# A change to a kernel

A Trainium2 kernel in Tile for eight cores. Each change is traced through the code before it is run; then its result is given, and at the end why.

## The inputs

From the reference program:

~~~python
kernel_name = 'mk_macaron_d1_jaxref_r8_55cd96'
~~~

The reference program's inputs, by name, type and shape, before any split over the cores:

~~~text
L0_attn_x: bfloat16 [8, 512, 128]
L0_attn_w_qkv: bfloat16 [3072, 128]
L0_attn_w_fproj: bfloat16 [64, 32]
L0_attn_b_fproj: bfloat16 [64]
L0_attn_w_out: bfloat16 [128, 1024]
L0_attn_b_out: bfloat16 [128]
L0_ffn_gate_w: bfloat16 [8, 128]
L0_ffn_we_gate: bfloat16 [8, 128, 128]
L0_ffn_we_up: bfloat16 [8, 128, 128]
L0_ffn_we_down: bfloat16 [8, 128, 128]
L0_ffn_ws_gate: bfloat16 [256, 128]
L0_ffn_ws_up: bfloat16 [256, 128]
L0_ffn_ws_down: bfloat16 [128, 256]
~~~

## The kernel

This version passes the check below.

~~~python
import math
from contextlib import ExitStack
import numpy as np
import concourse.bass as bass
import concourse.tile as tile
from concourse import mybir
FP32 = mybir.dt.float32
BF16 = mybir.dt.bfloat16
FP16 = mybir.dt.float16
ACT = mybir.ActivationFunctionType
ALU = mybir.AluOpType
AX = mybir.AxisListType
ENG = mybir.EngineType
T = 4
H = 16
E = 8
CAP = math.ceil(1.25 * 4096 * 2 / 8)
def input_shard_spec():
    eight = ("core_a", "core_b", "hbm")
    return {
        "L0_attn_x": (eight, None, None),
        "L0_attn_w_qkv": (eight, None),
        "L0_attn_w_out": (None, eight),
    }
def _tables():
    n, d = 512, 64
    freqs = np.float32(10000.0) ** (-np.arange(0, d, 2, dtype=np.float32) / np.float32(d))
    pos = np.arange(n, dtype=np.float32)
    ang = (pos[:, None] * freqs).astype(np.float32)
    sin = np.repeat(np.sin(ang), 2, axis=-1)
    cos = np.repeat(np.cos(ang), 2, axis=-1)
    ff = np.arange(1, 17, dtype=np.float32)
    pf = (pos[:, None] * ff).astype(np.float32)
    four = np.concatenate([np.sin(pf), np.cos(pf)], axis=-1)
    perm = np.array([4 * (j % 128) + j // 128 for j in range(n)])
    cosT = np.tile(cos[perm].T, (2, 1))
    sinT = np.tile(sin[perm].T, (2, 1))
    fourT = np.concatenate([four[perm].T, np.ones((1, n))], axis=0)
    return cosT.astype(np.float16), sinT.astype(np.float16), fourT.astype(np.float16)
def kernel(tc, ins, outs):
    nc = tc.nc
    out = outs[0]
    import ml_dtypes
    x = ins["L0_attn_x"]
    groups = [list(range(8))]
    cosT, sinT, fourT = _tables()
    ident_np = np.eye(128)
    cst_np = np.concatenate([ident_np, np.ones((128, 128))], axis=1).astype(ml_dtypes.bfloat16)
    tri_np = np.concatenate([np.triu(np.ones((128, 128)), 1), ident_np, np.ones((128, 128))], axis=1)
    lt_np = np.zeros((64, 128), np.float16)
    for c in range(8):
        lt_np[8 * c : 8 * c + c] = 1.0
    cst_d = nc.inline_tensor(cst_np, "cst")
    tri_d = nc.inline_tensor(tri_np.astype(np.float16), "tri")
    id32_d = nc.inline_tensor(ident_np.astype(np.float32), "id32")
    rope_d = nc.inline_tensor(np.concatenate([cosT, sinT], axis=1), "rope")
    four_d = nc.inline_tensor(fourT, "four")
    lt_d = nc.inline_tensor(lt_np, "ltm")
    pid = nc.sync.partition_id()
    with ExitStack() as st:
        cp = st.enter_context(tc.tile_pool(name="const", bufs=1))
        wp = st.enter_context(tc.tile_pool(name="work", bufs=2))
        ps = st.enter_context(tc.tile_pool(name="ps", bufs=2, space=bass.MemoryType.PSUM))
        st.enter_context(
            tc.manual_schedule(engines={ENG.PE, ENG.Activation, ENG.DVE, ENG.Pool, ENG.SP})
        )
        def bankA(shape, dt=FP32, name="a"):
            return ps.tile(shape, dt, tag="A", name=name)
        def bankB(shape, dt=FP32, name="b"):
            return ps.tile(shape, dt, tag="B", name=name)
        def bankC(shape, dt=FP32, name="c"):
            return ps.tile(shape, dt, tag="C", name=name)
        mm = nc.tensor.matmul
        warm = cp.tile([128, 512], BF16, name="warm")
        nc.gpsimd.memset(warm[:], 0.0)
        xb = cp.tile([128, T, 128], BF16, name="xb")
        nc.sync.dma_start(out=xb[:], in_=x[0, :, :].rearrange("(p t) d -> p t d", t=T))
        gw = cp.tile([8, 128], BF16, name="gw")
        nc.scalar.dma_start(out=gw[:], in_=ins["L0_ffn_gate_w"][:, :])
        nc.scalar.preload_act_table_set("natural_log_exp_and_others")
        cst = cp.tile([128, 256], BF16, name="cst_sb")
        nc.sync.dma_start(out=cst[:], in_=cst_d[:, :])
        ident, ones = cst[:, 0:128], cst[:, 128:256]
        def load_rows(name, n, eng):
            t = cp.tile([128, n, 128], BF16, name="raw_" + name)
            src = ins["L0_ffn_" + name]
            ap = src[:, :] if len(src.shape) == 2 else src[:, :, :].rearrange("e i h -> (e i) h")
            eng.dma_start(out=t[:], in_=ap.rearrange("(p n) h -> p n h", n=n))
            return t
        r_wsg = load_rows("ws_gate", 2, nc.sync)
        r_wsu = load_rows("ws_up", 2, nc.scalar)
        r_weg = load_rows("we_gate", 8, nc.sync)
        id32 = cp.tile([128, 128], FP32, name="id32_sb")
        nc.scalar.dma_start(out=id32[:], in_=id32_d[:, :])
        r_weu = load_rows("we_up", 8, nc.sync)
        r_qkv = cp.tile([128, 3, 128], BF16, name="raw_qkv")
        nc.sync.dma_start(out=r_qkv[:], in_=ins["L0_attn_w_qkv"][:, :].rearrange("(n p) h -> p n h", p=128))
        r_wo = cp.tile([128, 128], BF16, name="raw_wo")
        nc.sync.dma_start(out=r_wo[:], in_=ins["L0_attn_w_out"][:, :])
        r_wed = load_rows("we_down", 8, nc.sync)
        tri = cp.tile([128, 384], FP16, name="tri_sb")
        nc.sync.dma_start(out=tri[:], in_=tri_d[:, :])
        tris, ident16, ones16 = (tri[:, i * 128 : (i + 1) * 128] for i in range(3))
        r_wsd = cp.tile([128, 256], BF16, name="raw_wsd")
        nc.sync.dma_start(out=r_wsd[:], in_=ins["L0_ffn_ws_down"][:, :])
        ltc = cp.tile([8, 128], FP16, name="ltc")
        nc.sync.dma_start(out=ltc[:], in_=lt_d[bass.ds(pid * 8, 8), :])
        rope = cp.tile([128, 1024], FP16, name="rope_sb")
        nc.sync.dma_start(out=rope[:], in_=rope_d[:, :])
        four = cp.tile([33, 512], FP16, name="four_sb")
        nc.sync.dma_start(out=four[:], in_=four_d[:, :])
        wf = cp.tile([128, 33], BF16, name="wf")
        for k in range(2):
            nc.sync.dma_start(out=wf[k * 64 : (k + 1) * 64, 0:32], in_=ins["L0_attn_w_fproj"][:, :])
            nc.sync.dma_start(out=wf[k * 64 : (k + 1) * 64, 32:33], in_=ins["L0_attn_b_fproj"][:].unsqueeze(1))
        bo = cp.tile([1, 128], BF16, name="bo")
        nc.sync.dma_start(out=bo[:], in_=ins["L0_attn_b_out"][:].unsqueeze(0))
        V = cp.tile([128, T, H, 65], BF16, name="V")
        nc.gpsimd.memset(V[:, :, :, 64:65], 1.0)
        eps = cp.tile([128, 1], FP32, name="eps")
        nc.gpsimd.memset(eps[:], 1e-5)
        def pe_warm(n):
            pw = bankB([128, 512], name="pw")
            for _ in range(n):
                mm(pw[:], warm[:, 0:128], warm[:], start=True, stop=True)
        def rsqrt(dst, var):
            n = var.shape[-1]
            ve = wp.tile([128, n], FP32, tag="ve%d" % n, bufs=4, name="ve")
            nc.scalar.activation(ve[:], var, ACT.Ln, bias=eps[:])
            nc.scalar.activation(dst, ve[:], ACT.Exp, scale=-0.5)
        class LnRouter:
            def __init__(self, srcs, name):
                self.srcs = srcs
                mv = self.mv = wp.tile([128, T, 2], FP32, tag="mv", name="mv")
                s6 = wp.tile([128, T, 6], FP32, tag="s6r", name="s6r")
                for t in range(T):
                    nc.vector.bn_stats(s6[:, t, :], srcs[t])
                for t in range(T):
                    nc.vector.bn_aggr(mv[:, t, :], s6[:, t, :])
                self.rstd = wp.tile([128, T], FP32, tag="rstd", name="rstd")
                rsqrt(self.rstd[:], mv[:, :, 1])
                self.xn = [wp.tile([128, 128], FP32, tag="xn%d" % t, name="xn") for t in range(T)]
                self.x16 = cp.tile([128, 512], FP16, name="x16_" + name)
                self.xlo = cp.tile([128, 512], FP16, name="xlo_" + name)
                self.pt = {}
            def bias(self):
                self.nb = wp.tile([128, T], FP32, tag="nb", name="nb")
                nc.vector.scalar_tensor_tensor(self.nb[:], self.mv[:, :, 0], -1.0, self.rstd[:], ALU.mult, ALU.mult)
            def norm(self, t, act=False):
                if act:
                    nc.scalar.activation(
                        self.xn[t][:], self.srcs[t], ACT.Identity, scale=self.rstd[:, t : t + 1], bias=self.nb[:, t : t + 1]
                    )
                else:
                    nc.vector.tensor_scalar(
                        self.xn[t][:], self.srcs[t], self.mv[:, t, 0:1], self.rstd[:, t : t + 1], ALU.subtract, ALU.mult
                    )
            def turn(self, k):
                pt = self.pt[k] = bankC([128, 2, 128], name="ptx")
                for j in range(2):
                    nc.tensor.transpose(pt[:, j, :], self.xn[2 * k + j][:], id32[:])
            def high(self, k, act=False):
                sl = slice(k * 256, (k + 1) * 256)
                flat = self.pt[k][:].rearrange("p t d -> p (t d)")
                (nc.scalar.copy if act else nc.vector.tensor_copy)(self.x16[:, sl], flat)
            def low(self, k):
                sl = slice(k * 256, (k + 1) * 256)
                flat = self.pt[k][:].rearrange("p t d -> p (t d)")
                nc.vector.tensor_tensor(self.xlo[:, sl], flat, self.x16[:, sl], ALU.subtract)
        class W:
            pass
        w = W()
        class Router:
            def __init__(self, x16, xlo, name):
                self.name = name
                pl = self.pl = bankC([128, T, 8], name="pl")
                for t in range(T):
                    sl = slice(t * 128, (t + 1) * 128)
                    mm(pl[:, t, :], x16[:, sl], w.gate[:], start=True, stop=False)
                    mm(pl[:, t, :], xlo[:, sl], w.gate[:], start=False, stop=True)
            def choose(self):
                lg = self.lg = wp.tile([128, T, 8], FP32, tag="lg", name="lg")
                nc.vector.tensor_copy(lg[:], self.pl[:])
                mx = self.mx = wp.tile([128, T, 8], FP32, tag="mx", name="mx")
                for t in range(T):
                    nc.vector.max(mx[:, t, :], lg[:, t, :])
                mask = self.mask = wp.tile([128, T, 8], FP16, tag="mask", name="mask")
                nc.vector.tensor_tensor(mask[:], lg[:], mx[:, :, 1:2].to_broadcast([128, T, 8]), ALU.is_ge)
                pre = self.pre = wp.tile([128, T + 1, 8], FP16, tag="pre", name="pre")
                with nc.allow_low_precision("small integers"):
                    nc.vector.reduce_sum(pre[:, T, :], mask[:].rearrange("p t e -> p e t"), axis=AX.X)
                nc.gpsimd.memset(pre[:, 0, :], 0.0)
            def count(self):
                self.pc = bankC([1, 8], name="pc")
                mm(self.pc[:], ones16[:, 0:1], self.pre[:, T, :], start=True, stop=True)
            def share(self):
                mine = cp.tile([1, 8], FP16, name="mine_" + self.name)
                nc.vector.tensor_copy(mine[:], self.pc[:])
                every = self.every = cp.tile([8, 8], FP16, name="every_" + self.name)
                with tc.collective(replica_groups=groups, shared_outs=[every[:]], sems=1) as cc:
                    (recv,) = cc.sems
                    cc.remote_dma_broadcast_einops(every[:], mine[:], remote_sem=recv, repeat="R p f -> S (R p) f")
                    cc.wait_inc(recv, 16, acquire=[every[:]])
            def prefix(self):
                for t in range(T - 1):
                    nc.gpsimd.tensor_tensor(self.pre[:, t + 1, :], self.pre[:, t, :], self.mask[:, t, :], ALU.add)
            def weights(self):
                s12 = wp.tile([128, T, 1], FP32, tag="s12", name="s12")
                nc.vector.tensor_tensor(s12[:], self.mx[:, :, 0:1], self.mx[:, :, 1:2], ALU.add)
                z = wp.tile([128, T, 8], FP32, tag="z", name="z")
                nc.vector.scalar_tensor_tensor(
                    z[:], self.lg[:], 2.0, s12[:].to_broadcast([128, T, 8]), ALU.mult, ALU.subtract
                )
                th = self.th = wp.tile([128, T, 8], FP32, tag="th", name="th")
                nc.scalar.activation(th[:], z[:], ACT.Tanh, scale=0.5)
            def weights2(self):
                w2 = wp.tile([128, T, 8], FP32, tag="w2", name="w2")
                nc.gpsimd.tensor_scalar(w2[:], self.th[:], 0.5, 0.5, ALU.mult, ALU.add)
                self.comb = wp.tile([128, T, 8], FP32, tag="comb", name="comb")
                nc.gpsimd.tensor_tensor(self.comb[:], w2[:], self.mask[:], ALU.mult)
            def positions(self):
                pp = self.pp = bankC([128, T, 8], name="pp")
                bc = lambda a, n: a.unsqueeze(1).to_broadcast([n, T, 8])
                mm(pp[:], tris, bc(self.pre[:, T, :], 128), start=True, stop=False)
                mm(pp[:], ident16, self.pre[:, 0:T, :], start=False, stop=False)
                mm(pp[:], ltc[:], bc(self.every[:], 8), start=False, stop=True)
                self.ck = wp.tile([128, T, 8], FP32, tag="ck", name="ck")
                nc.vector.scalar_tensor_tensor(self.ck[:], pp[:], float(CAP), self.comb[:], ALU.is_lt, ALU.mult)
        gl = {}
        def glu_mm(j, x16):
            if j < 4 or j % 2 == 0:
                gu = bankA([128, 2, 512], name="gu")
                pg, pu = gu[:, 0, :], gu[:, 1, :]
            else:
                pg, pu = bankB([128, 512], name="pg")[:], bankC([128, 512], name="pu")[:]
            wg = w.sg[:, j, :] if j < 2 else w.eg[:, j - 2, :]
            wu = w.su[:, j, :] if j < 2 else w.eu[:, j - 2, :]
            mm(pg, wg, x16[:], start=True, stop=True)
            mm(pu, wu, x16[:], start=True, stop=True)
            gl[j] = (pg, pu)
        def glu_silu(j, pool=False):
            pg, pu = gl[j]
            sg = wp.tile([128, 512], FP16, tag="sg", bufs=4, name="sg")
            nc.scalar.activation(sg[:], pg, ACT.Silu)
            if pool:
                u = wp.tile([128, 512], FP16, tag="u", name="u")
                nc.scalar.copy(u[:], pu)
                pu = u[:]
            gl[j] = (sg, pu)
        def glu_h(j, hs, pool=False):
            sg, pu = gl[j]
            h = wp.tile([128, 512], FP16, tag="h%d" % j, bufs=1, name="h")
            (nc.gpsimd if pool else nc.vector).tensor_tensor(h[:], pu, sg[:], ALU.mult)
            hs[j] = h
        def glu(j, x16, hs, pool=False):
            glu_mm(j, x16)
            glu_silu(j, pool)
            glu_h(j, hs, pool)
        def down_mm(t, hs):
            sl = slice(t * 128, (t + 1) * 128)
            eo = bankA([128, 8, 128], name="eo")
            for e in range(8):
                mm(eo[:, e, :], hs[2 + e][:, sl], w.ed[:, e, :], start=True, stop=True)
            return eo
        def down_scale(t, eo, ck, act):
            sc = [wp.tile([128, 4, 128], FP16, tag="sc%d" % k, name="sc") for k in range(2)]
            for k in range(2):
                if k == 1 and act:
                    for e in range(4):
                        nc.scalar.mul(sc[1][:, e, :], eo[:, 4 + e, :], ck[:, t, 4 + e : 5 + e])
                else:
                    sl = slice(4 * k, 4 * k + 4)
                    nc.vector.tensor_tensor(
                        sc[k][:], eo[:, sl, :], ck[:, t, sl].unsqueeze(2).to_broadcast([128, 4, 128]), ALU.mult
                    )
            return sc
        def down_shared(t, hs, resid):
            sl = slice(t * 128, (t + 1) * 128)
            py = bankC([128, 128], name="py")
            for j in range(2):
                mm(py[:], hs[j][:, sl], w.sd[:, j, :], start=(j == 0), stop=False)
            if resid is not None:
                mm(py[:], ident, resid, start=False, stop=False)
            return py
        def down_acc(py, sc):
            for e in range(8):
                mm(py[:], ident, sc[e // 4][:, e % 4, :], start=False, stop=(e == 7))
        pe_warm(7)
        pg = bankC([128, 8], BF16, name="pg")
        nc.tensor.transpose(pg[:], gw[:], ident[0:8, 0:8])
        w.gate = cp.tile([128, 8], BF16, name="T_gate")
        w.sg = cp.tile([128, 2, 128], BF16, name="T_sg")
        w.su = cp.tile([128, 2, 128], BF16, name="T_su")
        w.sd = cp.tile([128, 2, 128], BF16, name="T_sd")
        w.eg = cp.tile([128, 8, 128], BF16, name="T_eg")
        w.eu = cp.tile([128, 8, 128], BF16, name="T_eu")
        w.ed = cp.tile([128, 8, 128], BF16, name="T_ed")
        def t_shared():
            pt = bankB([128, 4, 128], BF16, name="pt")
            for j in range(2):
                nc.tensor.transpose(pt[:, j, :], r_wsg[:, j, :], ident)
            for j in range(2):
                nc.tensor.transpose(pt[:, 2 + j, :], r_wsu[:, j, :], ident)
            return pt
        def t_expert(raw, dst):
            pt = bankB([128, 8, 128], BF16, name="pt")
            for j in range(8):
                nc.tensor.transpose(pt[:, j, :], raw[:, j, :], ident)
            dv = dst[:].rearrange("h e (q j) -> h j e q", j=8)
            sv = pt[:].rearrange("h j (e q) -> h j e q", q=16)
            return [(dv[:, :, 4 * k : 4 * k + 4, :], sv[:, :, 4 * k : 4 * k + 4, :]) for k in range(2)]
        def t_down():
            pt = bankB([128, 8, 128], BF16, name="pt")
            for j in range(8):
                nc.tensor.transpose(pt[:, j, :], r_wed[:, j, :], ident)
            dv = w.ed[:].rearrange("m e (q j) -> m j e q", j=8)
            sv = pt[:].rearrange("m j (e q) -> m j e q", q=16)
            nc.scalar.mul(dv, sv, 0.5)
        def t_down_shared():
            pt = bankB([128, 2, 128], BF16, name="pt")
            for j in range(2):
                nc.tensor.transpose(pt[:, j, :], r_wsd[:].rearrange("p (q j) -> p j q", j=2)[:, j, :], ident)
            nc.vector.tensor_scalar(w.sd[:], pt[:], 0.5, None, ALU.mult)
        wmine = cp.tile([128, 6, 128], BF16, name="wmine")
        womine = cp.tile([128, 128], BF16, name="womine")
        wall = cp.tile([128, 8, 6, 128], BF16, name="wall")
        wo = cp.tile([128, 8, 128], BF16, name="wo")
        def t_attn():
            pt = bankB([128, 4, 128], BF16, name="pt")
            for j in range(3):
                nc.tensor.transpose(pt[:, j, :], r_qkv[:, j, :], ident)
            nc.tensor.transpose(pt[:, 3, :], r_wo[:], ident)
            nc.vector.tensor_copy(wmine[:, 0:3, :], pt[:, 0:3, :])
            nc.vector.tensor_copy(womine[:], pt[:, 3, :])
            rv = wmine[:, 3:6, :].rearrange("p c (h i) -> p c h i", h=2)
            sv = wmine[:, 0:3, :].rearrange("p c (h i two) -> p c h i two", h=2, two=2)
            nc.gpsimd.tensor_scalar(rv[:, :, :, 0:32], sv[:, :, :, :, 1], -1.0, 0.0, ALU.mult, ALU.add)
            nc.gpsimd.tensor_copy(rv[:, :, :, 32:64], sv[:, :, :, :, 0])
        def share_attn():
            with tc.collective(replica_groups=groups, shared_outs=[wall[:]], sems=1) as cc:
                (recv,) = cc.sems
                cc.remote_dma_broadcast_einops(
                    wall[:].rearrange("p r c d -> p r (c d)"), wmine[:].rearrange("p c d -> p (c d)"),
                    remote_sem=recv, repeat="R p f -> S p R f",
                )
                cc.wait_inc(recv, 16, acquire=[wall[:]])
        def share_wo():
            with tc.collective(replica_groups=groups, shared_outs=[wo[:]], sems=1) as cc:
                (recv,) = cc.sems
                cc.remote_dma_broadcast_einops(wo[:], womine[:], remote_sem=recv, repeat="R p f -> S p R f")
                cc.wait_inc(recv, 16, acquire=[wo[:]])
        def block(g):
            return wall[:, g // 3, g % 3, :]
        def rblock(g):
            return wall[:, g // 3, 3 + g % 3, :]
        pts = t_shared()
        l0 = LnRouter([xb[:, t, :] for t in range(T)], "f1")
        nc.scalar.copy(w.gate[:], pg[:])
        nc.scalar.preload_act_table(ACT.Silu)
        l0.norm(0)
        l0.norm(1)
        nc.vector.tensor_copy(w.sg[:], pts[:, 0:2, :])
        nc.vector.tensor_copy(w.su[:], pts[:, 2:4, :])
        l0.norm(2)
        l0.norm(3)
        l0.turn(0)
        l0.turn(1)
        l0.high(0)
        l0.high(1, True)
        l0.low(0)
        l0.low(1)
        x16, xlo = l0.x16, l0.xlo
        eg = t_expert(r_weg, w.eg)
        nc.scalar.copy(*eg[0])
        hs = {}
        glu_mm(0, x16)
        eu = t_expert(r_weu, w.eu)
        nc.vector.tensor_copy(*eu[0])
        r1 = Router(x16, xlo, "f1")
        glu_mm(1, x16)
        glu_silu(0)
        r1.choose()
        r1.count()
        glu_silu(1)
        nc.scalar.copy(*eg[1])
        glu_h(0, hs)
        r1.share()
        glu_mm(2, x16)
        glu_silu(2)
        glu_h(1, hs)
        nc.vector.tensor_copy(*eu[1])
        glu_mm(3, x16)
        glu_silu(3)
        glu_h(2, hs)
        t_attn()
        share_attn()
        glu_mm(4, x16)
        glu_silu(4, True)
        glu_h(3, hs)
        r1.weights()
        glu_h(4, hs, True)
        glu_mm(5, x16)
        glu_silu(5)
        glu_h(5, hs)
        t_down()
        r1.prefix()
        r1.weights2()
        glu_mm(6, x16)
        glu_silu(6)
        glu_h(6, hs)
        t_down_shared()
        share_wo()
        glu_mm(7, x16)
        glu_silu(7, True)
        glu_h(7, hs, True)
        r1.positions()
        glu_mm(8, x16)
        glu_silu(8)
        glu_h(8, hs)
        pf = bankB([33, 128], BF16, name="pf")
        nc.tensor.transpose(pf[:], wf[:], ident)
        wfT = cp.tile([33, 128], BF16, name="wfT")
        nc.scalar.copy(wfT[:], pf[:])
        glu_mm(9, x16)
        glu_silu(9)
        glu_h(9, hs)
        nc.scalar.preload_act_table_set("natural_log_exp_and_others")
        fenc = cp.tile([128, 512], FP16, name="fenc")
        x1 = cp.tile([128, T, 128], FP32, name="x1")
        xa = cp.tile([128, T, 128], FP16, name="xa")
        xaT = cp.tile([128, 512], FP16, name="xaT")
        mv1 = cp.tile([128, T, 2], FP32, name="mv1")
        rstd1 = cp.tile([128, T], FP32, name="rstd1")
        def ln1_a(t, py):
            nc.scalar.copy(x1[:, t, :], py[:])
            s6 = wp.tile([128, 6], FP32, tag="s6", bufs=4, name="s6")
            nc.vector.bn_stats(s6[:], x1[:, t, :])
            nc.vector.bn_aggr(mv1[:, t, :], s6[:])
        def ln1_b(t, n):
            rsqrt(rstd1[:, t : t + n], mv1[:, t : t + n, 1])
            for k in range(t, t + n):
                nc.vector.tensor_scalar(
                    xa[:, k, :], x1[:, k, :], mv1[:, k, 0:1], rstd1[:, k : k + 1], ALU.subtract, ALU.mult
                )
        def ln1_c(t):
            pt = bankB([128, 128], FP16, name="ptn")
            nc.tensor.transpose(pt[:], xa[:, t, :], ident16)
            nc.scalar.copy(xaT[:, t * 128 : (t + 1) * 128], pt[:])
        pvs = {}
        def proj_v(t):
            pv = pvs[t] = bankA([128, 2, 512], name="pv")
            for k in range(2):
                for b in range(4):
                    mm(pv[:, k, b * 128 : (b + 1) * 128], xaT[:, t * 128 : (t + 1) * 128], block(16 + 4 * k + b), start=True, stop=True)
        def copy_v(t):
            nc.scalar.copy(V[:, t, :, 0:64], pvs[t][:].rearrange("p k (h d) -> p (k h) d", d=64))
        ck = r1.ck
        eo0 = down_mm(0, hs)
        eo1 = down_mm(1, hs)
        sc0 = down_scale(0, eo0, ck, False)
        py0 = down_shared(0, hs, xb[:, 0, :])
        down_acc(py0, sc0)
        sc1 = down_scale(1, eo1, ck, True)
        eo2 = down_mm(2, hs)
        py1 = down_shared(1, hs, xb[:, 1, :])
        down_acc(py1, sc1)
        sc2 = down_scale(2, eo2, ck, False)
        ln1_a(0, py0)
        eo3 = down_mm(3, hs)
        py2 = down_shared(2, hs, xb[:, 2, :])
        down_acc(py2, sc2)
        ln1_a(1, py1)
        sc3 = down_scale(3, eo3, ck, True)
        ln1_b(0, 2)
        ln1_a(2, py2)
        ln1_c(0)
        ln1_c(1)
        ln1_b(2, 1)
        py3 = down_shared(3, hs, xb[:, 3, :])
        down_acc(py3, sc3)
        ln1_a(3, py3)
        ln1_b(3, 1)
        proj_v(0)
        pfe = bankC([128, 512], name="pfe")
        mm(pfe[:], wfT[:], four[:], start=True, stop=True)
        ln1_c(2)
        ln1_c(3)
        nc.vector.tensor_copy(fenc[:], pfe[:])
        attnT = cp.tile([128, 8, 512], FP16, name="attnT")
        recs = cp.tile([128, H, T], FP32, name="recs")
        rot = {}
        def proj_mm(c, which):
            g = c + (8 if which == 0 else 0)
            p1 = bankB([128, 512], name="p1")
            mm(p1[:], block(g), xaT[:], start=True, stop=True)
            p2 = bankB([128, 512], name="p2")
            mm(p2[:], rblock(g), xaT[:], start=True, stop=True)
            return p1, p2
        def rope_mul(p, k):
            t = wp.tile([128, 512], FP16, tag="t%d" % k, bufs=3, name="t")
            nc.vector.tensor_tensor(t[:], p[k][:], rope[:, 512 * k : 512 * k + 512], ALU.mult)
            return t
        def proj(c, which):
            p = proj_mm(c, which)
            return rope_mul(p, 0), rope_mul(p, 1)
        def rope_f(tt, eng):
            t1f = wp.tile([128, 512], FP16, tag="t1f", bufs=3, name="t1f")
            eng.tensor_tensor(t1f[:], tt[0][:], fenc[:], ALU.add)
            return t1f, tt[1]
        def rope_add(c, which, tt, eng):
            r = wp.tile([128, 512], FP16, tag="r%d" % which, bufs=3, name="r")
            eng.tensor_tensor(r[:], tt[0][:], tt[1][:], ALU.add)
            rot[c, which] = r
        Ps = {}
        def scores(c, kt):
            S = bankA([128, 2, 512], name="S")
            kr, qr = rot[c, 0], rot[c, 1]
            for h2 in range(2):
                rows = slice(h2 * 64, (h2 + 1) * 64)
                mm(S[:, h2, :], kr[rows, kt * 128 : (kt + 1) * 128], qr[rows, :], start=True, stop=True)
            if kt == 0:
                Ps[c] = wp.tile([128, T, 2, 512], BF16, tag="P", name="P")
            return S
        def expo(c, kt, S):
            nc.scalar.activation(Ps[c][:, kt, :, :], S[:], ACT.Exp, scale=0.125)
        aos = {}
        pos = {}
        def pv(c, h2, kts=range(T)):
            hh = 2 * c + h2
            if 0 in kts:
                pos[c, h2] = bankC([128, T, 65], name="po")
            po = pos[c, h2]
            for kt in kts:
                for qt in range(T):
                    mm(
                        po[:, qt, :], Ps[c][:, kt, h2, qt * 128 : (qt + 1) * 128], V[:, kt, hh, :],
                        start=(kt == 0 and qt == 0), stop=(kt == T - 1), skip_group_check=True,
                    )
        def recip(c, h2):
            nc.vector.reciprocal(recs[:, 2 * c + h2, :], pos[c, h2][:, :, 64])
        def norm(c, h2):
            if h2 == 0:
                aos[c] = wp.tile([128, T, 128], FP16, tag="ao", name="ao")
            nc.vector.tensor_tensor(
                aos[c][:, :, h2 * 64 : (h2 + 1) * 64], pos[c, h2][:, :, 0:64],
                recs[:, 2 * c + h2, :].unsqueeze(2).to_broadcast([128, T, 64]), ALU.mult,
            )
        backs = {}
        def back_T(c):
            pt = (bankC if c < 6 else bankA)([128, T, 128], FP16, name="pt")
            for t in range(T):
                nc.tensor.transpose(pt[:, t, :], aos[c][:, t, :], ident16)
            backs[c] = pt
        def back_copy(c):
            nc.vector.tensor_copy(attnT[:, c, :], backs[c][:].rearrange("p t d -> p (t d)"))
        pyo = []
        def oproj(k, stop=False):
            for t in range(T):
                mm(
                    pyo[t // 2][:, t % 2, :], attnT[:, k, t * 128 : (t + 1) * 128], wo[:, k, :],
                    start=False, stop=stop, skip_group_check=True,
                )
        tk = proj(0, 0)
        copy_v(0)
        tk = rope_f(tk, nc.gpsimd)
        proj_v(1)
        copy_v(1)
        tq = proj(0, 1)
        rope_add(0, 0, tk, nc.vector)
        tq = rope_f(tq, nc.vector)
        rope_add(0, 1, tq, nc.vector)
        proj_v(2)
        copy_v(2)
        tk = proj(1, 0)
        proj_v(3)
        copy_v(3)
        S = scores(0, 0)
        tk = rope_f(tk, nc.gpsimd)
        rope_add(1, 0, tk, nc.gpsimd)
        for c in range(8):
            expo(c, 0, S)
            S = scores(c, 1)
            expo(c, 1, S)
            if c == 0:
                tq = proj(1, 1)
                tq = rope_f(tq, nc.gpsimd)
            else:
                if c > 1:
                    back_T(c - 2)
                pv(c - 1, 0)
                recip(c - 1, 0)
                if c > 1:
                    back_copy(c - 2)
                norm(c - 1, 0)
            if c == 7:
                pyo.extend(bankB([128, 2, 128], name="pyo") for _ in range(2))
                for t in range(T):
                    mm(pyo[t // 2][:, t % 2, :], id32[:], x1[:, t, :], start=(t % 2 == 0), stop=False, skip_group_check=True)
                    mm(pyo[t // 2][:, t % 2, :], ones[0:1, :], bo[:], start=False, stop=False, skip_group_check=True)
            S = scores(c, 2)
            expo(c, 2, S)
            if c < 6:
                p = proj_mm(c + 2, 0)
                t1 = rope_mul(p, 0)
                if c < 7:
                    rope_add(c + 1, 1, tq, nc.vector)
                tk = (t1, rope_mul(p, 1))
                tk = rope_f(tk, nc.gpsimd)
                rope_add(c + 2, 0, tk, nc.gpsimd)
            elif c < 7:
                rope_add(c + 1, 1, tq, nc.vector)
            S = scores(c, 3)
            expo(c, 3, S)
            if c > 0:
                pv(c - 1, 1)
                recip(c - 1, 1)
            if c < 7:
                S = scores(c + 1, 0)
            if c < 6:
                p = proj_mm(c + 2, 1)
                t1 = rope_mul(p, 0)
                if c > 0:
                    norm(c - 1, 1)
                tq = (t1, rope_mul(p, 1))
                tq = rope_f(tq, nc.gpsimd)
            elif c > 0:
                norm(c - 1, 1)
            if c == 7:
                back_T(6)
                back_copy(6)
                pv(7, 0, (0, 1, 2))
                pv(7, 1, (0, 1, 2))
                for k in range(7):
                    oproj(k)
        pv(7, 0, (3,))
        recip(7, 0)
        pv(7, 1, (3,))
        recip(7, 1)
        norm(7, 0)
        norm(7, 1)
        back_T(7)
        nc.scalar.copy(attnT[:, 7, :], backs[7][:].rearrange("p t d -> p (t d)"))
        oproj(7, True)
        x2 = cp.tile([128, T, 128], FP32, name="x2")
        l2 = LnRouter([pyo[t // 2][:, t % 2, :] for t in range(T)], "f2")
        l2.bias()
        l2.norm(0)
        l2.norm(1)
        l2.norm(2, True)
        l2.norm(3, True)
        nc.scalar.preload_act_table(ACT.Silu)
        l2.turn(0)
        l2.turn(1)
        for k in range(2):
            l2.high(k)
        for k in range(2):
            l2.low(k)
        x16, xlo = l2.x16, l2.xlo
        hs = {}
        glu_mm(0, x16)
        glu_silu(0)
        r2 = Router(x16, xlo, "f2")
        glu_mm(1, x16)
        glu_silu(1)
        r2.choose()
        r2.count()
        glu_h(0, hs)
        r2.share()
        glu_h(1, hs)
        glu(2, x16, hs)
        r2.prefix()
        r2.weights()
        glu(3, x16, hs, True)
        r2.weights2()
        for k in range(2):
            nc.scalar.copy(x2[:, 2 * k : 2 * k + 2, :], pyo[k][:])
        glu(4, x16, hs)
        glu(5, x16, hs)
        glu(6, x16, hs, True)
        r2.positions()
        glu(7, x16, hs)
        glu(8, x16, hs)
        glu(9, x16, hs)
        ck = r2.ck
        res = [cp.tile([128, 2, 128], BF16, name="res%d" % k) for k in range(2)]
        gath = [cp.tile([128, 8, 256], BF16, name="gath%d" % k) for k in range(2)]
        def final(t, py):
            nc.vector.tensor_tensor(res[t // 2][:, t % 2, :], py[:], x2[:, t, :], ALU.add)
        def gather(k):
            with tc.collective(replica_groups=groups, shared_outs=[gath[k][:]], sems=1) as cc:
                (recv,) = cc.sems
                cc.remote_dma_broadcast_einops(
                    gath[k][:], res[k][:].rearrange("p t d -> p (t d)"), remote_sem=recv, repeat="R p f -> S p R f"
                )
                cc.wait_inc(recv, 16, acquire=[gath[k][:]])
            nc.sync.dma_start(
                out=out[:, :, :].rearrange("r (p t) d -> p r t d", t=T)[:, :, 2 * k : 2 * k + 2, :],
                in_=gath[k][:].rearrange("p r (t d) -> p r t d", t=2),
            )
        eo0 = down_mm(0, hs)
        eo1 = down_mm(1, hs)
        sc0 = down_scale(0, eo0, ck, False)
        py0 = down_shared(0, hs, None)
        down_acc(py0, sc0)
        sc1 = down_scale(1, eo1, ck, True)
        eo2 = down_mm(2, hs)
        py1 = down_shared(1, hs, None)
        down_acc(py1, sc1)
        final(0, py0)
        sc2 = down_scale(2, eo2, ck, False)
        final(1, py1)
        gather(0)
        eo3 = down_mm(3, hs)
        py2 = down_shared(2, hs, None)
        down_acc(py2, sc2)
        sc3 = down_scale(3, eo3, ck, True)
        final(2, py2)
        py3 = down_shared(3, hs, None)
        down_acc(py3, sc3)
        final(3, py3)
        gather(1)
~~~

## The check

Each version is built for the chip and then run in the instruction-level simulator with its race detector on. The run must end, and the outputs must be finite and agree with the reference within bounds. A version can fail by a data race, a semaphore race, a deadlock, NaN or inf, wrong values, a read of memory that it has not written, or a refusal by the build. The simulator fills memory that was never written with NaN and refuses most reads of bytes that still belong to an earlier tile. Tile gives a tile its slot at its first write; tiles of one tag take their slots in the order in which the code first writes them, while other ready work may be reordered; a deadlock over slots is found when the kernel is built.

## Change 1, to the kernel above

~~~diff
--- before.py
+++ after.py
@@ -113,8 +113,8 @@
         for k in range(2):
             nc.sync.dma_start(out=wf[k * 64 : (k + 1) * 64, 0:32], in_=ins["L0_attn_w_fproj"][:, :])
             nc.sync.dma_start(out=wf[k * 64 : (k + 1) * 64, 32:33], in_=ins["L0_attn_b_fproj"][:].unsqueeze(1))
-        bo = cp.tile([1, 128], BF16, name="bo")
-        nc.sync.dma_start(out=bo[:], in_=ins["L0_attn_b_out"][:].unsqueeze(0))
+        bo = cp.tile([128, 128], BF16, name="bo")
+        nc.sync.dma_start(out=bo[:], in_=ins["L0_attn_b_out"][:].unsqueeze(0).to_broadcast([128, 128]))
         V = cp.tile([128, T, H, 65], BF16, name="V")
         nc.gpsimd.memset(V[:, :, :, 64:65], 1.0)
         eps = cp.tile([128, 1], FP32, name="eps")
@@ -179,11 +179,16 @@
                     mm(pl[:, t, :], x16[:, sl], w.gate[:], start=True, stop=False)
                     mm(pl[:, t, :], xlo[:, sl], w.gate[:], start=False, stop=True)
             def choose(self):
+                self.choose_a()
+                self.choose_b()
+            def choose_a(self):
                 lg = self.lg = wp.tile([128, T, 8], FP32, tag="lg", name="lg")
                 nc.vector.tensor_copy(lg[:], self.pl[:])
-                mx = self.mx = wp.tile([128, T, 8], FP32, tag="mx", name="mx")
+                self.mx = mx = wp.tile([128, T, 8], FP32, tag="mx", name="mx")
                 for t in range(T):
                     nc.vector.max(mx[:, t, :], lg[:, t, :])
+            def choose_b(self):
+                lg, mx = self.lg, self.mx
                 mask = self.mask = wp.tile([128, T, 8], FP16, tag="mask", name="mask")
                 nc.vector.tensor_tensor(mask[:], lg[:], mx[:, :, 1:2].to_broadcast([128, T, 8]), ALU.is_ge)
                 pre = self.pre = wp.tile([128, T + 1, 8], FP16, tag="pre", name="pre")
@@ -228,7 +233,7 @@
                 nc.vector.scalar_tensor_tensor(self.ck[:], pp[:], float(CAP), self.comb[:], ALU.is_lt, ALU.mult)
         gl = {}
         def glu_mm(j, x16):
-            if j < 4 or j % 2 == 0:
+            if j < 3 or j % 2 == 0:
                 gu = bankA([128, 2, 512], name="gu")
                 pg, pu = gu[:, 0, :], gu[:, 1, :]
             else:
@@ -258,25 +263,25 @@
             glu_h(j, hs, pool)
         def down_mm(t, hs):
             sl = slice(t * 128, (t + 1) * 128)
-            eo = bankA([128, 8, 128], name="eo")
+            eo = [bankB([128, 4, 128], name="eo"), bankC([128, 4, 128], name="eo")]
             for e in range(8):
-                mm(eo[:, e, :], hs[2 + e][:, sl], w.ed[:, e, :], start=True, stop=True)
+                mm(eo[e // 4][:, e % 4, :], hs[2 + e][:, sl], w.ed[:, e, :], start=True, stop=True)
             return eo
         def down_scale(t, eo, ck, act):
             sc = [wp.tile([128, 4, 128], FP16, tag="sc%d" % k, name="sc") for k in range(2)]
             for k in range(2):
                 if k == 1 and act:
                     for e in range(4):
-                        nc.scalar.mul(sc[1][:, e, :], eo[:, 4 + e, :], ck[:, t, 4 + e : 5 + e])
+                        nc.scalar.mul(sc[1][:, e, :], eo[1][:, e, :], ck[:, t, 4 + e : 5 + e])
                 else:
                     sl = slice(4 * k, 4 * k + 4)
                     nc.vector.tensor_tensor(
-                        sc[k][:], eo[:, sl, :], ck[:, t, sl].unsqueeze(2).to_broadcast([128, 4, 128]), ALU.mult
+                        sc[k][:], eo[k][:], ck[:, t, sl].unsqueeze(2).to_broadcast([128, 4, 128]), ALU.mult
                     )
             return sc
         def down_shared(t, hs, resid):
             sl = slice(t * 128, (t + 1) * 128)
-            py = bankC([128, 128], name="py")
+            py = bankA([128, 128], name="py")
             for j in range(2):
                 mm(py[:], hs[j][:, sl], w.sd[:, j, :], start=(j == 0), stop=False)
             if resid is not None:
@@ -374,33 +379,34 @@
         nc.scalar.copy(*eg[0])
         hs = {}
         glu_mm(0, x16)
+        glu_silu(0)
         eu = t_expert(r_weu, w.eu)
-        nc.vector.tensor_copy(*eu[0])
+        nc.scalar.copy(*eu[0])
+        glu_mm(1, x16)
+        glu_h(0, hs)
         r1 = Router(x16, xlo, "f1")
-        glu_mm(1, x16)
-        glu_silu(0)
-        r1.choose()
-        r1.count()
         glu_silu(1)
         nc.scalar.copy(*eg[1])
-        glu_h(0, hs)
-        r1.share()
         glu_mm(2, x16)
+        r1.choose_a()
         glu_silu(2)
         glu_h(1, hs)
+        r1.choose_b()
         nc.vector.tensor_copy(*eu[1])
         glu_mm(3, x16)
+        r1.count()
         glu_silu(3)
         glu_h(2, hs)
+        r1.share()
         t_attn()
         share_attn()
         glu_mm(4, x16)
         glu_silu(4, True)
         glu_h(3, hs)
-        r1.weights()
         glu_h(4, hs, True)
         glu_mm(5, x16)
         glu_silu(5)
+        r1.weights()
         glu_h(5, hs)
         t_down()
         r1.prefix()
@@ -409,10 +415,9 @@
         glu_silu(6)
         glu_h(6, hs)
         t_down_shared()
-        share_wo()
         glu_mm(7, x16)
-        glu_silu(7, True)
-        glu_h(7, hs, True)
+        glu_silu(7)
+        glu_h(7, hs)
         r1.positions()
         glu_mm(8, x16)
         glu_silu(8)
@@ -426,6 +431,10 @@
         glu_h(9, hs)
         nc.scalar.preload_act_table_set("natural_log_exp_and_others")
         fenc = cp.tile([128, 512], FP16, name="fenc")
+        pfe = bankA([128, 512], name="pfe")
+        mm(pfe[:], wfT[:], four[:], start=True, stop=True)
+        nc.scalar.copy(fenc[:], pfe[:])
+        share_wo()
         x1 = cp.tile([128, T, 128], FP32, name="x1")
         xa = cp.tile([128, T, 128], FP16, name="xa")
         xaT = cp.tile([128, 512], FP16, name="xaT")
@@ -481,11 +490,8 @@
         ln1_a(3, py3)
         ln1_b(3, 1)
         proj_v(0)
-        pfe = bankC([128, 512], name="pfe")
-        mm(pfe[:], wfT[:], four[:], start=True, stop=True)
         ln1_c(2)
         ln1_c(3)
-        nc.vector.tensor_copy(fenc[:], pfe[:])
         attnT = cp.tile([128, 8, 512], FP16, name="attnT")
         recs = cp.tile([128, H, T], FP32, name="recs")
         rot = {}
@@ -554,6 +560,11 @@
         def back_copy(c):
             nc.vector.tensor_copy(attnT[:, c, :], backs[c][:].rearrange("p t d -> p (t d)"))
         pyo = []
+        x1b = cp.tile([128, T, 128], FP32, name="x1b")
+        def out_init(k):
+            pyo.append(bankB([128, 2, 128], name="pyo"))
+            for t in range(2):
+                mm(pyo[k][:, t, :], id32[:], x1b[:, 2 * k + t, :], start=(t == 0), stop=False, skip_group_check=True)
         def oproj(k, stop=False):
             for t in range(T):
                 mm(
@@ -577,6 +588,7 @@
         S = scores(0, 0)
         tk = rope_f(tk, nc.gpsimd)
         rope_add(1, 0, tk, nc.gpsimd)
+        nc.gpsimd.tensor_tensor(x1b[:], x1[:], bo[:].unsqueeze(1).to_broadcast([128, T, 128]), ALU.add)
         for c in range(8):
             expo(c, 0, S)
             S = scores(c, 1)
@@ -593,10 +605,7 @@
                     back_copy(c - 2)
                 norm(c - 1, 0)
             if c == 7:
-                pyo.extend(bankB([128, 2, 128], name="pyo") for _ in range(2))
-                for t in range(T):
-                    mm(pyo[t // 2][:, t % 2, :], id32[:], x1[:, t, :], start=(t % 2 == 0), stop=False, skip_group_check=True)
-                    mm(pyo[t // 2][:, t % 2, :], ones[0:1, :], bo[:], start=False, stop=False, skip_group_check=True)
+                oproj(1)
             S = scores(c, 2)
             expo(c, 2, S)
             if c < 6:
@@ -609,38 +618,55 @@
                 rope_add(c + 2, 0, tk, nc.gpsimd)
             elif c < 7:
                 rope_add(c + 1, 1, tq, nc.vector)
+                out_init(0)
+            else:
+                oproj(2)
+                oproj(3)
             S = scores(c, 3)
             expo(c, 3, S)
             if c > 0:
                 pv(c - 1, 1)
                 recip(c - 1, 1)
+                norm(c - 1, 1)
             if c < 7:
                 S = scores(c + 1, 0)
             if c < 6:
                 p = proj_mm(c + 2, 1)
                 t1 = rope_mul(p, 0)
-                if c > 0:
-                    norm(c - 1, 1)
                 tq = (t1, rope_mul(p, 1))
                 tq = rope_f(tq, nc.gpsimd)
-            elif c > 0:
-                norm(c - 1, 1)
+            elif c < 7:
+                out_init(1)
+                oproj(0)
             if c == 7:
+                oproj(4)
                 back_T(6)
                 back_copy(6)
                 pv(7, 0, (0, 1, 2))
                 pv(7, 1, (0, 1, 2))
-                for k in range(7):
-                    oproj(k)
+                oproj(5)
+                oproj(6)
         pv(7, 0, (3,))
         recip(7, 0)
         pv(7, 1, (3,))
         recip(7, 1)
-        norm(7, 0)
-        norm(7, 1)
-        back_T(7)
-        nc.scalar.copy(attnT[:, 7, :], backs[7][:].rearrange("p t d -> p (t d)"))
-        oproj(7, True)
+        aos[7] = wp.tile([128, T, 128], FP16, tag="ao", name="ao")
+        for k in range(2):
+            sl = slice(2 * k, 2 * k + 2)
+            for h2 in range(2):
+                nc.vector.tensor_tensor(
+                    aos[7][:, sl, h2 * 64 : (h2 + 1) * 64], pos[7, h2][:, sl, 0:64],
+                    recs[:, 14 + h2, sl].unsqueeze(2).to_broadcast([128, 2, 64]), ALU.mult,
+                )
+            pt = bankA([128, 2, 128], FP16, name="pt")
+            for j in range(2):
+                nc.tensor.transpose(pt[:, j, :], aos[7][:, 2 * k + j, :], ident16)
+            nc.scalar.copy(attnT[:, 7, k * 256 : (k + 1) * 256], pt[:].rearrange("p t d -> p (t d)"))
+            for t in range(2 * k, 2 * k + 2):
+                mm(
+                    pyo[k][:, t % 2, :], attnT[:, 7, t * 128 : (t + 1) * 128], wo[:, 7, :],
+                    start=False, stop=True, skip_group_check=True,
+                )
         x2 = cp.tile([128, T, 128], FP32, name="x2")
         l2 = LnRouter([pyo[t // 2][:, t % 2, :] for t in range(T)], "f2")
         l2.bias()
~~~

### Trace

1. Hunks in order.
- `bo` becomes [128, 128], loaded by a DRAM broadcast.
- `choose` is split into `choose_a` and `choose_b`.
- `glu_mm` uses bankA for j < 3 or even j, so j = 3 moves to tags B and C.
- `eo` becomes two one-bank tiles (B, C), and `py` moves to tag A.
- First FFN: new order of silu, `choose_*`, `count`, `share`, `weights`; `eu[0]` is copied on ScalarE; j = 7 moves to VectorE.
- `pfe` moves to tag A, before the down projections. `share_wo` is later.
- `x1b` and `out_init` are new, and `oproj` is spread over c = 6 and 7.
- `norm(c-1, 1)` is earlier. The head-pair 7 tail is done in halves.

2. PSUM space. Tag A is sized by `[128, 2, 512]` FP32, 4096 bytes, so 2 slots take 4 banks. B and C hold at most 2048 bytes and take 2 banks each. The sum is 8. An `eo` half is 4*128*4 = 2048 bytes, exactly one bank, so no matmul output crosses a bank.

3. `bo`. Source `.unsqueeze(0).to_broadcast([128, 128])` repeats row 0, and the destination names each element once. The Trainium skill's DMA page allows a source to repeat. All 128 partitions are written before `x1b` reads them. Both dtypes are BF16, so the sync queue makes no cast.

4. First FFN, tag A: glu0, glu1, glu2, glu4, glu6, glu8, `pfe`. glu2 takes glu0's slot, and `glu_h(0, hs)` stands before `glu_mm(2, x16)`. glu4 needs glu1 (`glu_h(1, hs)` precedes it). `pfe` needs glu6, freed by `glu_h(6, hs)`.

5. Tag B: pw, `pts`, eg pt, eu pt, pg3, attn pt, pg5, down pt, shared pt, pg7, pf, pg9. pg3 needs eg pt, and `nc.scalar.copy(*eg[1])` precedes. attn pt needs eu pt: `nc.vector.tensor_copy(*eu[1])` precedes `t_attn()`. pg5 needs pg3, read by `glu_silu(3)`. The rest alternate with earlier readers.

6. Tag C: pg, ptx0, ptx1, pl, pu3, pc, pu5, pu7, pp, pu9. pc needs pl, freed by `choose_a`. pu5 needs pu3 (`glu_h(3)`). pu7 needs pc, read in `r1.share()`. pp needs pu5 (`glu_h(5)`). pu9 needs pu7, and `glu_h(7, hs)` precedes. All readers stand before the claimants.

7. Names in the router. `choose_b` reads `self.lg, self.mx`, both set in `choose_a`. `count` reads `self.pre[:, T, :]` from `choose_b`. `weights` and `prefix` come after both. `every` is received before `positions`. For expert weights, `glu_mm(2)` uses e = 0, from `eg[0]` and `eu[0]`. e = 4 is first used by `glu_mm(6)`, after both second halves. These copies precede their reads.

8. Down projection. eo0 takes pf's and pp's slots, eo1 pg9's and pu9's. py0 takes glu8's A slot, py1 `pfe`'s. eo2 needs eo0: `sc0` precedes. eo3 needs eo1: `sc1` precedes. py2 needs py0, read by `ln1_a(0, py0)` before it. py3 needs py1, read by `ln1_a(1, py1)`. `proj_v(0)` needs py2, read by `ln1_a(2, py2)`. `ln1_c(0)` needs eo2's B half, `ln1_c(1)` eo3's; `sc2` and `sc3` come first. Indices: `eo[1][:, e, :]` pairs with `ck` column 4+e, as `down_acc` expects. ScalarE on eo[1] and VectorE on eo[0] are in different banks.

9. `pfe` reads `wfT`, written by `nc.scalar.copy(wfT[:], pf[:])`, and `four`. `fenc` is complete before `rope_f`. ScalarE may read PSUM.

10. `share_wo` moved. It sends `womine` from `t_attn` and fills `wo`, first read by `oproj(0)` at c = 6. Each collective has its own `recv` and waits for 16, here with `acquire=[wo[:]]`. Every core runs the same order: counts, `wall`, `wo`. No crossbar transpose runs beside them.

11. `x1b`: a Pool add of `x1` and broadcast `bo`, all SBUF, FP32 out. It stands after every `ln1_a` and before `out_init(0)`. It replaces the `ones[0:1, :]` x `bo` matmul, same sum up to rounding. `out_init` uses start only for t = 0. This clears the bank's bits; t = 1 then overwrites its own clear columns, and later matmuls accumulate. Does anything else start in those banks? Each `pyo` owns a bank, so nothing does.

12. `oproj` by trip. c = 6: `out_init(0)`, `out_init(1)`, `oproj(0)`; attnT[0] was copied at c = 2. At c = 7, k = 1, 2, 3, 4 read copies made at c = 3 to 6; k = 5 was copied at c = 7's `back_copy(5)`; k = 6 follows `back_copy(6)`. k = 7 is in the tail. Each k is added once. B slots: the last `proj_mm` is at c = 5 (for chunk 7), its tiles read by `rope_mul` before `out_init`.

13. Tail. `aos[7]` needs aos[5]'s slot, read by `back_T(5)`. For half k, both h2 writes fill rows 2k and 2k+1 over 128 columns before the transposes. `recs[:, 14 + h2, sl]` is heads 14 and 15, written by both `recip` calls. The A slots used held S tiles and `backs[6]`, whose readers are earlier. attnT slices k*256 match t*128 for t = 2k, 2k+1.

14. Second FFN, tag B. Both slots hold `pyo` until `nc.scalar.copy(x2...)`, written after `glu(3, x16, hs, True)`. Now pg3 also claims B: is this a cycle? With each queue frozen in code order that would stop, so the stated reordering of ready work must be what lets it through. The copies depend only on finished `pyo`, not on pg3. After them pg3 takes pyo[0]'s slot and pg5 pyo[1]'s. In true dependencies there is no cycle. This is the least certain place.

15. Rest of second FFN. C: pl, pc, pu3, pu5, pp, pu7, pu9, eo. pp needs pu3, copied out by the Pool path; pu9 needs pp, freed by `ck`. A: 0, 1, 2, 4, 6, 8, py. py2 needs py0, read by `final(0, py0)`.

16. Early `norm(c - 1, 1)` follows `recip(c - 1, 1)`, and `aos[c-1]` was made in the first half of the trip. `back_T(c-1)` comes a trip later.

17. Weighing. No wrong index, missing writer, illegal operand or true slot cycle appears. The riskiest new access is pg3 in tag B of the second FFN while `pyo` is live. It is closed by the x2 copies, which do not need pg3 and can run when ready. A pass is the forecast, with deadlock as the residual risk.

Verdict before the run: it passes the check (chance of passing: 77 in 100).

### Result

The version deadlocked.

~~~text
concourse.bass_interp.DeadlockException: Deadlock detected!
Tile pg_1433 (needed by I-1435, InstMatmult from kernel.py::243) is waiting for a slot of tag 'B' of pool 'ps' (bufs=2); all of that tag's slots are held by pyo_1157, pyo_1187.
If the tiles on a line above must be live at the same time, raise bufs= for their tag or give some of them another tag.
Core 0, ins I-1436, InstMatmult from kernel.py::244 deadlocked waiting for instruction I-1435, InstMatmult from kernel.py::243 to start in instruction I-1436
Core 0, ins I-1438, InstActivation from kernel.py::249 deadlocked waiting for instruction I-1435, InstMatmult from kernel.py::243 to complete in instruction I-1438
Core 0, ins I-1440, InstTensorCopy from kernel.py::252 deadlocked waiting for instruction I-1436, InstMatmult from kernel.py::244 to complete in instruction I-1440
Core 0, ins I-1440, InstTensorCopy from kernel.py::252 deadlocked waiting for instruction I-1438, InstActivation from kernel.py::249 to start in instruction I-1440
Core 0, ins I-1442, InstTensorTensor from kernel.py::258 deadlocked waiting for instruction I-1440, InstTensorCopy from kernel.py::252 to complete in instruction I-1442
Core 0, ins I-1442, InstTensorTensor from kernel.py::258 deadlocked waiting for instruction I-1438, InstActivation from kernel.py::249 to complete in instruction I-1442
Core 0, ins I-1444, InstTensorScalarPtr from kernel.py::223 deadlocked waiting for instruction I-1442, InstTensorTensor from kernel.py::258 to start in instruction I-1444
Core 0, ins I-1446, InstTensorTensor from kernel.py::225 deadlocked waiting for instruction I-1444, InstTensorScalarPtr from kernel.py::223 to complete in instruction I-1446
Core 0, ins I-1447, InstTensorCopy from kernel.py::702 deadlocked waiting for instruction I-1440, InstTensorCopy from kernel.py::252 to start in instruction I-1447
Core 0, ins I-1448, InstTensorCopy from kernel.py::70
~~~

## Trying a fix

pg_1433 waits for tag B, whose two slots hold pyo_1157 and pyo_1187. It is pg of `glu(3, x16, hs, True)`, sent to B by `j < 3`. The last pyo readers, the x2 copies, come later: I-1447 (line 702) waits for I-1440 (line 252, the u copy) to start, which waits for silu I-1438 and matmul I-1436, both held by I-1435, pg's first matmul. The circle closes through ScalarE's order, which step 14 left out of its dependencies. The message is cut and prints nothing of pc, also claimed before the copies. A repair must finish reading pyo before either claim. Copying before `r2.choose()` does so and keeps j = 3 in B and C.

~~~diff
--- before.py
+++ after.py
@@ -689,4 +689,6 @@
         glu_mm(1, x16)
         glu_silu(1)
+        for k in range(2):
+            nc.scalar.copy(x2[:, 2 * k : 2 * k + 2, :], pyo[k][:])
         r2.choose()
         r2.count()
@@ -699,6 +701,4 @@
         glu(3, x16, hs, True)
         r2.weights2()
-        for k in range(2):
-            nc.scalar.copy(x2[:, 2 * k : 2 * k + 2, :], pyo[k][:])
         glu(4, x16, hs)
         glu(5, x16, hs)
~~~

The copies now follow only the silus of j = 0 and 1, whose tiles are in tag A, and all other pyo reads are written earlier. pg of j = 3 can take pyo[0]'s slot and pg of j = 5 that of pyo[1]. PSUM stays at eight banks and x2 keeps its values. The residual risk is a later fault that the deadlock hid, since the run never reached the simulator's checks. Chance of passing: 87 in 100.

The patched version passed the check.

The build accepted the order and the check passed; nothing was run on a chip. The patch cures the fault. "must finish reading pyo before either claim" asks too much: the first kernel passes with the copies written after `r2.count()`. "follow only the silus" overlooks ScalarE work such as `l2.norm(2, True)`. Given up is the copies' later place, behind glu 3. No hunk was tested alone.

## Why change 1 failed

Under a `tc.manual_schedule` that names `ENG.Activation`, ScalarE work keeps its written order: the message makes one copy wait for an earlier one "to start", though they share no data. A read that frees a slot must therefore not stand, on such a queue, behind work that needs the slot.

Before the change, j = 3 took tag A through `j < 4`, so the Silu and the `u` copy ahead of the x2 copies needed no slot that `pyo` held. `pc`, claimed before those copies in the first kernel too, is in tag C (`bankC`) and needs no slot that `pyo` held.

On a chip. The build stops while the instructions are being ordered, so no program exists and nothing reaches a chip.

On a chip. The build stops while the instructions are being ordered, so no program exists and nothing reaches a chip.

The trace in hindsight. Step 14 reached the right place, pg3 claiming tag B while `pyo` is live, then closed it with "the stated reordering of ready work must be what lets it through". It assumed that the x2 copies could overtake earlier ScalarE work. The check's sentence on reordering is general, and the kernel names this queue in `tc.manual_schedule`, which the step did not weigh. "In true dependencies there is no cycle" left out the queue edge from the `u` copy to the x2 copy.

Step 17 repeated the mistake by calling the risk closed and denying a true slot cycle. Comparing the old and new `glu_mm` condition with the position of the copies on ScalarE's queue would have shown it. Step 16 also errs, without effect on the result: "`back_T(c-1)` comes a trip later" does not hold at c = 7, where `back_T(6)` stands in the same trip, after `norm(c - 1, 1)`. The patched version leaves every other hunk as it was, and no second fault showed.

To carry over. When a change moves a tile to another PSUM tag in a kernel with manually scheduled engines, list the live holders of that tag at every call of the shared helper. If the holders fill the tag, check that at least one of them has all its remaining readers ahead, on their queues, of everything that depends on the new tile.
